# A change to a kernel

A Trainium2 kernel in raw Bass. Each change is traced through the code before it is run; then its result is given, and at the end why.

## The inputs

The reference program's inputs, by name, type and shape:

~~~text
x: float32 [8, 128, 128]
ctx_768: float32 [8, 128, 96]
L0_attn_W_in: float32 [128, 684]
L0_attn_W_out: float32 [256, 128]
L0_attn_dt_bias: float32 [4]
L0_attn_D_param: float32 [4]
L0_attn_Bn_g: float32 [64]
L0_attn_Bn_b: float32 [64]
L0_attn_Cn_g: float32 [64]
L0_attn_Cn_b: float32 [64]
L0_xattn_w_q: float32 [128, 1024]
L0_xattn_w_kv: float32 [96, 2048]
L0_xattn_w_out: float32 [1024, 128]
L0_xattn_b_out: float32 [128]
L0_ffn_w1: float32 [8, 512, 128]
L0_ffn_w2: float32 [8, 128, 256]
L0_ffn_router_w: float32 [8, 128]
L1_attn_W_qkv: float32 [384, 128]
L1_attn_b_qkv: float32 [384]
L1_attn_W_out: float32 [128, 128]
L1_attn_b_out: float32 [128]
L1_xattn_Wq: float32 [128, 1024]
L1_xattn_Wk: float32 [96, 1024]
L1_xattn_Wv: float32 [96, 1024]
L1_xattn_Wo: float32 [1024, 128]
L1_xattn_bo: float32 [128]
L1_xattn_q_down: float32 [128, 32]
L1_xattn_q_up: float32 [32, 1024]
L1_xattn_q_alpha: float32 [1]
L1_xattn_k_down: float32 [96, 32]
L1_xattn_k_up: float32 [32, 1024]
L1_xattn_k_alpha: float32 [1]
L1_xattn_v_down: float32 [96, 32]
L1_xattn_v_up: float32 [32, 1024]
L1_xattn_v_alpha: float32 [1]
L1_xattn_o_down: float32 [1024, 32]
L1_xattn_o_up: float32 [32, 128]
L1_xattn_o_alpha: float32 [1]
L1_xattn_Wk_ipa: float32 [96, 1024]
L1_xattn_Wv_ipa: float32 [96, 1024]
L1_ffn_w_router: float32 [128, 8]
L1_ffn_w_gating: float32 [128, 8]
L1_ffn_w_gate: float32 [8, 128, 512]
L1_ffn_w_up: float32 [8, 128, 512]
L1_ffn_w_down: float32 [8, 512, 128]
~~~

## The kernel

This version passes the check below. Parts that the changes do not touch are left out, as marked.

~~~python
from contextlib import ExitStack
import numpy as np
import concourse.bass as bass
from concourse import mybir
F32 = mybir.dt.float32
BF16 = mybir.dt.bfloat16
F32R = mybir.dt.float32r
ALU = mybir.AluOpType
ACT = mybir.ActivationFunctionType
AX = mybir.AxisListType.X
P = 128
NB = 8
# ... lines 13 to 22 left out
NE = 8
HALF = NB * P // 2
# ... lines 25 to 37 left out
    def wait(self, n=None):
# ... lines 39 to 197 left out
    upper, strict, after = (sb(n, [P, P]) for n in ("upper", "strict", "after"))
# ... lines 199 to 314 left out
class MixSteps:
    NI = NB * IPA
    def __init__(self, pg, ctx, start, last_banks):
        self.pg, self.w, self.start = pg, pg.cross_w[1], start
        (self.alpha_scaled, self.ready, self.read, self.added, self.zeroed, self.norm_order, self.var_ready, self.rstd_ready,
         self.xn_ready) = pg.sems("fl", "alpha_scaled ready read added zeroed norm_order var_ready rstd_ready xn_ready")
# ... lines 321 to 329 left out
        self.counter = {u: start.s_read if u[0] == "S" else self.added if u[0] in "qkvo" else self.read for u in uses}
        self.nth = {u: sum(self.counter[v] is self.counter[u] for v in uses[:i + 1]) for i, u in enumerate(uses)}
        self.before = {u: uses[i - 2] for i, u in enumerate(uses) if i >= 2 and u not in self.own_bank}
# ... lines 333 to 508 left out
    def vector_product(self, dve, c, h):
# ... lines 510 to 515 left out
        self.pg.nc.vector.scalar_tensor_tensor(self.half(c, h), self.bank(u)[0:rows, :], self.alpha[0:rows, m:m + 1], self.half(c, h),
                                               ALU.mult, ALU.add).then_inc(self.added, 1)
# ... lines 518 to 1047 left out
        before = {u: max([count[v] for v in uses[:i] if bank_of(v) == bank_of(u)], default=0) for i, u in enumerate(uses)}
# ... lines 1049 to 1530 left out
        self.before = {(u, b): ([v for v, c in last[:i] if c == b] or [None])[-1] for i, (u, b) in enumerate(last)}
# ... lines 1532 to 2107 left out
class FeedForward:
# ... lines 2109 to 2267 left out
    def tensor(self, pe, last_sum):
        pg, layer, nc, K, FT, EARLY, BK = self.pg, self.layer, self.pg.nc, self.K, self.FT, self.EARLY, self.BK
        PER, TB, F = 2 * FT, HALF // P, FT * P
# ... lines 2271 to 2298 left out
        def output(e, n):
            p = e % 2
            pe.wait_ge(h_done, PER * e + (n + 1) * FT)
            if e:
                pe.wait_ge(x_done, 2 * e - 1 + n)
            elif n:
                pe.wait_ge(lg_read, K)
            for b in range(TB):
                for t in range(FT):
                    mm = nc.tensor.matmul(y_ps[n][:, b * D:(b + 1) * D], h[n][:, t, b * P:(b + 1) * P],
                                          down[p][:, t, :], start=(t == 0), stop=(t == FT - 1))
            mm.then_inc(y_ready, 1)
# ... lines 2311 to 2336 left out
        for n in range(2):
            output(0, n)
        for e in range(1, NE):
# ... lines 2340 to 2350 left out
            for n in range(2):
                output(e, n)
    def scalar(self, act):
        pg, layer, nc, K, FT, EARLY, BK = self.pg, self.layer, self.pg.nc, self.K, self.FT, self.EARLY, self.BK
        PER, TB, F = 2 * FT, HALF // P, FT * P
# ... lines 2356 to 2403 left out
    def vector(self, dve):
        pg, layer, nc, K, FT, EARLY, BK = self.pg, self.layer, self.pg.nc, self.K, self.FT, self.EARLY, self.BK
        PER, TB, F = 2 * FT, HALF // P, FT * P
# ... lines 2407 to 2476 left out
class TransposedFeedForward(FeedForward):
    LAG = 3
    def __init__(self, pg, ctx, side):
        super().__init__(pg, 1, ctx, side)
        (self.d_high, self.d_low, self.high_done, self.split_done, self.out_done, self.scaled, self.added, self.cw_done,
         self.cwt_ready, self.cwt_copied, self.cw_out, self.cw_in_even, self.cw_in_odd, self.turned, self.out_in) = pg.sems("tf", (
            "down_high down_low h_high h_low out_done scaled added weights_done weights_transposed weights_copied "
            "weights_out even_weights_in odd_weights_in turned_back out_in"))
        self.PER, self.N = 2 * self.FT, NE * 2 * self.FT
    def late_buffers(self, ctx, side, o, qk, vo):
        FT, F = self.FT, self.FT * P
# ... lines 2488 to 2545 left out
    def sync(self, sp, early_ready, early_count):
# ... lines 2547 to 2551 left out
        def broadcast(e):
            if e >= 2:
                sp.wait_ge(self.scaled, 2 * e - 2)
            sp.dma_start(self.cw_all[e % 2], cw_dram[e].partition_broadcast(P)).then_inc((self.cw_in_even, self.cw_in_odd)[e % 2], 16)
# ... lines 2556 to 2571 left out
    def gpsimd(self, pool):
        nc, V = self.pg.nc, self.pg.nc.gpsimd
        def add(e, n):
            pool.wait_ge(self.scaled, 2 * e + n + 1)
            if e >= 2:
                pool.wait_ge(self.added, 2 * e + n - 3)
            acc = self.acc[:, HALF * n:HALF * (n + 1)]
            V.tensor_tensor(acc, acc, self.tmp[n], ALU.add).then_inc(self.added, 1)
        self.gpsimd_rstd(pool, NB - 1)
        for b in range(self.EARLY, NB):
            self.gpsimd_low(pool, b, self.late_copied, b - self.EARLY + 1)
        for e in range(1, NE):
            if e >= 2:
                add(e - 1, 0)
            if e + 1 < NE:
                self.weights_low(pool, e + 1)
                self.down_low(pool, e + 1)
            if e >= 2:
                add(e - 1, 1)
    def tensor(self, pe, last_sum):
        pg, nc, K = self.pg, self.pg.nc, self.K
        FT, PER, N, LAG, TB = self.FT, self.PER, self.N, self.LAG, HALF // P
        xs, (dh, dl) = self.xs, self.down_parts
        def hidden(i):
            e, n, t = self.split(i)
            p, cols = e % 2, slice(n * HALF, (n + 1) * HALF)
            if i % PER == 0:
                pe.wait_ge(self.w_low, e + 1)
            for g, ps in enumerate((self.gate_ps[i % 2], self.up_ps[i % 3])):
                if g == 0 and i >= 2:
                    pe.wait_ge(self.act_done, i - 1)
                if g == 1 and i >= 3:
                    pe.wait_ge(self.h_done, i - 2)
                for q, (wp, xp) in enumerate(((self.low, 0), (self.high, 1), (self.high, 0))):
                    mm = nc.tensor.matmul(ps[:, :], wp[p][:, g, t * P:(t + 1) * P], xs[xp][:, cols], start=(q == 0), stop=(q == 2))
            mm.then_inc(self.gu_ready, 1)
        def output(i):
            e, n, t = self.split(i)
            p = e % 2
            if i % PER == 0:
                pe.wait_ge(self.d_low, e + 1)
            if e and t == 0:
                pe.wait_ge(self.scaled, 2 * e - 1 + n)
            pe.wait_ge(self.split_done, i + 1)
            for q, (wp, hp) in enumerate(((dl, self.h_high), (dh, self.h_low), (dh, self.h_high))):
                mm = nc.tensor.matmul(self.y_ps[n][:, :], wp[p][:, t, :], hp[i % 4], start=(t == 0 and q == 0), stop=(t == FT - 1 and q == 2))
            mm.then_inc(self.out_done, 1)
        def logits():
            pe.wait_ge(self.router_in, 16 * K)
            pe.wait_ge(self.late_copied, 2)
            for b in range(NB):
                mm = nc.tensor.matmul(self.lg_ps[:, b * K * NE:(b + 1) * K * NE], self.xt[:, b, :], self.w_router[:, :], start=True, stop=True)
            mm.then_inc(self.lg_ready, 1)
        def transpose_weights(n):
            if n:
                pe.wait_ge(self.cwt_copied, 1)
            else:
                pe.wait_ge(self.cw_done, 1)
            for b in range(TB):
                mm = nc.tensor.transpose(self.cwt_ps[:, b * P:(b + 1) * P], self.cw[:, n * TB + b, :], pg.ident[:, :])
            mm.then_inc(self.cwt_ready, 1)
        def turn_back(m, part):
            b0, n = self.turns[m]
            for b in range(n):
                cols = slice((b0 + b) % TB * P, ((b0 + b) % TB + 1) * P)
                src = self.tmp[b0 // TB][:, cols] if part else self.acc[:, (b0 + b) * P:(b0 + b + 1) * P]
                mm = nc.tensor.matmul(self.turned_ps[m][:, b * P:(b + 1) * P], src, pg.ident[:, :], start=(part == 0 and b == 0),
                                      stop=(part == 1 and b == n - 1))
            return mm
        pe.wait_ge(self.low_ready, TB)
        hidden(0)
        hidden(1)
        pe.wait_ge(last_sum, 4)
        self.tensor_transpose(pe, NB - 2, self.xt_ps[0], self.xt_ready)
        hidden(2)
        pe.wait_ge(self.late_copied, 1)
        self.tensor_transpose(pe, NB - 1, self.xt_ps[1], self.xt_ready)
        hidden(3)
        logits()
        output(0)
        pe.wait_ge(self.low_ready, NB)
        for i in range(4, N):
            hidden(i)
# ... lines 2655 to 2670 stand in the diff
    def scalar(self, act):
        nc, N, PER = self.pg.nc, self.N, self.PER
        s, lg = self.s, self.lg
        def silu(i):
            act.wait_ge(self.gu_ready, i + 1)
            if i >= 4:
                act.wait_ge(self.split_done, i - 3)
            nc.scalar.activation(s[i % 4], self.gate_ps[i % 2][:, :], ACT.Silu).then_inc(self.act_done, 1)
        def high(i):
            act.wait_ge(self.h_done, i + 1)
            if i >= 4:
                act.wait_ge(self.out_done, i - 3)
            nc.scalar.copy(self.h_high[i % 4], s[i % 4]).then_inc(self.high_done, 1)
        def copy_late(b):
            self.scalar_copy(act, b, self.xt_ps[b - self.EARLY], self.xt_ready, b - self.EARLY + 1, self.late_copied)
        def copy_weights(n):
            act.wait_ge(self.cwt_ready, n + 1)
            nc.scalar.copy(self.cw_t[:, n * HALF:(n + 1) * HALF], self.cwt_ps).then_inc(self.cwt_copied, 1)
        silu(0)
        silu(1)
        copy_late(NB - 2)
        silu(2)
        high(0)
        copy_late(NB - 1)
        high(1)
        silu(3)
        high(2)
        for i in range(4, N):
            e, k = i // PER, i % PER
            silu(i)
            high(i - 1)
            if i == 4:
                act.wait_ge(self.sub_done, 1)
                nc.scalar.activation(lg[:, :, :, :], lg[:, :, :, :], ACT.Exp).then_inc(self.e_done, 1)
            if i in (6, 7):
                copy_weights(i - 6)
            if 0 < e < NE - 1 and k == 2:
                self.weights_high(act, e + 1)
            if 0 < e < NE - 1 and k == 4:
                self.down_high(act, e + 1)
        high(N - 1)
    def vector(self, dve):
        pg, V, K, N, FT, PER = self.pg, self.pg.nc.vector, self.K, self.N, self.FT, self.PER
        s, lg, mx, sm, pr, total = self.s, self.lg, self.mx, self.sm, self.pr, self.total
        o = Order(dve, self.order_sem)
        def product(i):
            dve.wait_ge(self.act_done, i + 1)
            V.tensor_tensor(s[i % 4], s[i % 4], self.up_ps[i % 3][:, :], ALU.mult).then_inc(self.h_done, 1)
        def low(i):
            dve.wait_ge(self.high_done, i + 1)
            V.tensor_tensor(self.h_low[i % 4], s[i % 4], self.h_high[i % 4], ALU.subtract).then_inc(self.split_done, 1)
        def scale(e, n):
            cols = slice(HALF * n, HALF * (n + 1))
            dve.wait_ge(self.out_done, PER * e + FT * (n + 1))
            dve.wait_ge((self.cw_in_even, self.cw_in_odd)[e % 2], 16 * (e // 2 + 1))
            if e >= 2:
                dve.wait_ge(self.added, 2 * (e - 2) + n + 1)
            V.tensor_tensor(self.tmp[n] if e else self.acc[:, cols], self.y_ps[n][:, :], self.cw_all[e % 2][:, cols],
                            ALU.mult).then_inc(self.scaled, 1)
        def scale_last():
            dve.wait_ge(self.out_done, N)
            for m in range(2):
                cols = slice(HALF // 2 * m, HALF // 2 * (m + 1))
                V.tensor_tensor(self.tmp[1][:, cols], self.y_ps[1][:, cols], self.cw_all[(NE - 1) % 2][:, HALF:][:, cols],
                                ALU.mult).then_inc(self.scaled, 1)
        def router_shift():
            dve.wait_ge(self.lg_ready, 1)
            src = self.lg_ps.rearrange("p (b k e) -> p b k e", b=NB, k=K)
            for k in range(K):
                V.tensor_scalar(lg[:, :, k, :], src[:, :, k, :], 10.0 if k else 1.0, None, ALU.mult).then_inc(self.lg_read, 1)
            dve.wait_ge(self.lg_read, K)
            o.after(V.tensor_reduce(mx[:, :, :], lg[:, :, :, :], AX, ALU.max))
            V.tensor_tensor(lg[:, :, :, :], lg[:, :, :, :], bc(mx[:, :, :].unsqueeze(3), [P, NB, K, NE]),
                            ALU.subtract).then_inc(self.sub_done, 1)
        def router_weights():
            dve.wait_ge(self.e_done, 1)
            both = pr[:, :, 0, :]
            o.after(V.tensor_reduce(sm[:, :, :], lg[:, :, :, :], AX, ALU.add))
            o.after(V.reciprocal(sm[:, :, :], sm[:, :, :]))
            o.after(V.tensor_tensor(pr[:, :, :, :], lg[:, :, :, :], bc(sm[:, :, :].unsqueeze(3), [P, NB, K, NE]), ALU.mult))
            o.after(V.tensor_tensor(both, both, pr[:, :, 1, :], ALU.mult))
            o.after(V.tensor_reduce(total[:, :], both, AX, ALU.add))
            o.after(V.tensor_scalar(total[:, :], total[:, :], 1e-9, None, ALU.add))
            o.after(V.reciprocal(total[:, :], total[:, :]))
            V.tensor_tensor(self.cw[:, :, :], both, bc(total[:, :].unsqueeze(2), [P, NB, NE]), ALU.mult).then_inc(self.cw_done, 1)
        def add_turned(m):
            b0, n = self.turns[m]
            dve.wait_ge(self.turned, m + 1)
            x = pg.x[:, b0:b0 + n, :].rearrange("p b d -> p (b d)")
            V.tensor_tensor(x, self.turned_ps[m][:, 0:n * P], x, ALU.add).then_inc(self.x_done, 1)
        self.vector_stats(dve, NB - 1)
        product(0)
        self.vector_apply(dve, NB - 1)
        for i in range(1, N):
            if i == N - 1:
                scale(NE - 1, 0)
            product(i)
            if i == 3:
                router_shift()
            low(i - 1)
            if i == 4:
                router_weights()
            if i in (10, 12):
                scale(0, i // 2 - 5)
            if i % FT == FT - 1 and PER + FT < i < N - 1:
                scale(*self.split(i - FT)[0:2])
        low(N - 1)
        add_turned(0)
        scale_last()
        for m in range(1, 3):
            add_turned(m)
def decoder(nc, a, out):
    with ExitStack() as ctx:
        early_ctx, cross0_ctx = ExitStack(), ExitStack()
        pg = Program(nc, ctx, early_ctx, cross0_ctx, a, out)
        with ExitStack() as fold_ctx:
            fold0 = FoldOutputs(pg, fold_ctx)
            setup(pg, fold0)
            ssm = state_space(pg, early_ctx, fold0)
        w0 = pg.cross_w[0]
        w0["q"], w0["k"] = (pg.sbuf(f"c0_{n}", [P if n == "q" else DC, INNER], ctx=cross0_ctx, side="right") for n in "qk")
        start = CrossStart(pg, 0, cross0_ctx, "right")
        state_space_mix(pg, start, *ssm)
        early_ctx.close()
        pg.recycle_sems()
        with ExitStack() as ffn_ctx:
            cross_attention(pg, 0, "right", FeedForward(pg, 0, ffn_ctx, "left"), start)
            cross0_ctx.close()
        image_weights(pg, ctx)
        start = CrossStart(pg, 1, ctx, "left")
        self_attention(pg, start)
        pg.recycle_sems()
        with ExitStack() as ffn_ctx:
            cross_attention(pg, 1, "left", TransposedFeedForward(pg, ffn_ctx, "right"), start)
_INS = [
    'x', 'ctx_768', 'L0_attn_W_in', 'L0_attn_W_out', 'L0_attn_dt_bias', 'L0_attn_D_param', 'L0_attn_Bn_g',
    'L0_attn_Bn_b', 'L0_attn_Cn_g', 'L0_attn_Cn_b', 'L0_xattn_w_q', 'L0_xattn_w_kv', 'L0_xattn_w_out',
    'L0_xattn_b_out', 'L0_ffn_w1', 'L0_ffn_w2', 'L0_ffn_router_w', 'L1_attn_W_qkv', 'L1_attn_b_qkv',
    'L1_attn_W_out', 'L1_attn_b_out', 'L1_xattn_Wq', 'L1_xattn_Wk', 'L1_xattn_Wv', 'L1_xattn_Wo', 'L1_xattn_bo',
    'L1_xattn_q_down', 'L1_xattn_q_up', 'L1_xattn_q_alpha', 'L1_xattn_k_down', 'L1_xattn_k_up',
    'L1_xattn_k_alpha', 'L1_xattn_v_down', 'L1_xattn_v_up', 'L1_xattn_v_alpha', 'L1_xattn_o_down',
    'L1_xattn_o_up', 'L1_xattn_o_alpha', 'L1_xattn_Wk_ipa', 'L1_xattn_Wv_ipa', 'L1_ffn_w_router',
    'L1_ffn_w_gating', 'L1_ffn_w_gate', 'L1_ffn_w_up', 'L1_ffn_w_down'
]
# ... lines 2815 to 2829 left out
~~~

## The check

Each version is built for the chip and then run in the instruction-level simulator with its race detector on. The run must end, and the outputs must be finite and agree with the reference within bounds. A version can fail by a data race, a semaphore race, a deadlock, NaN or inf, wrong values, a read of memory that it has not written, or a refusal by the build. The simulator fills memory that was never written with NaN and refuses most reads of bytes that still belong to an earlier tile.

## Change 1, to the kernel above

~~~diff
--- before.py
+++ after.py
@@ -2655,16 +2655,16 @@
             output(i - LAG)
             if i in (6, 7):
                 transpose_weights(i - 6)
+        output(N - 3)
         pe.wait_ge(self.added, 2 * (NE - 2) - 1)
         turn_back(0, 0)
-        output(N - 3)
         pe.wait_ge(self.scaled, 2 * NE - 1)
         turn_back(0, 1).then_inc(self.turned, 1)
-        output(N - 2)
+        for i in range(N - 2, N):
+            output(i)
         pe.wait_ge(self.added, 2 * (NE - 2))
         for m in range(1, 3):
             turn_back(m, 0)
-        output(N - 1)
         for m in range(1, 3):
             pe.wait_ge(self.scaled, 2 * NE - 1 + m)
             turn_back(m, 1).then_inc(self.turned, 1)
~~~

### Trace

1. The diff, hunk by hunk.
 - `output(N - 3)` moves above `pe.wait_ge(self.added, 2 * (NE - 2) - 1)` and `turn_back(0, 0)`. It touches `y_ps[1]`, `h_high`/`h_low` and `out_done`.
 - `output(N - 2)` becomes the first trip of a loop over N-2, N-1, still after `turn_back(0, 1)`.
 - `output(N - 1)` moves above `pe.wait_ge(self.added, 2 * (NE - 2))` and the part-0 calls `turn_back(1, 0)`, `turn_back(2, 0)`. It touches `y_ps[1]` and `out_done`; those calls touch `acc` and `turned_ps[1..2]`.

2. Numbers. NE = 8, so the waits are `added` 11, `scaled` 15, `added` 12, `scaled` 16 and 17. FT is not printed. FT = 3 would make `output(6)`, at i = 9, wait for the first scale, which the vector queue issues only after `product(10)`; that would hang, so FT is at least 4. With FT = 4 as example, PER = 8 and N = 64.

3. Does moving `output(61)` up hang anything? It waits `split_done` 62, from `low(61)`, which the vector engine issues at i = 62. That needs `high(61)`, whose wait is `out_done` 58, given by `output(57)`. None of this needs `turn_back`. Its t is FT-3, nonzero, so there is no `scaled` wait and no start flag. This closes with `pe.wait_ge(self.split_done, i + 1)`.

4. Can the tail hang elsewhere? `scaled` 15 comes from `scale(7, 0)` at vector i = 63, which needs `out_done` 60 (`output(59)`, already issued) and `added` 11. `add(6, 0)` needs `scaled` 13, issued by the vector engine at i = 55. `output(63)` waits `split_done` 64, from `low(63)`, which precedes `add_turned(0)` on the vector queue. `scale_last` waits `out_done` 64, now available sooner. No cycle appears.

5. PSUM accumulation. The group in `y_ps[1]` opens at t = 0 and closes at t = FT-1 in both orders. The `turned_ps` layout is left out, but every part-0 write keeps or gains predecessors: `turn_back(0, 0)` follows one more output, and `turn_back(1, 0)` follows `output(63)`. Could `turned_ps[1]` or `[2]` be `y_ps[1]`? The earlier order opened them before `output(N - 1)` accumulated there, so a passing kernel cannot have shared that bank.

6. What did the moved wait guard? Its direct purpose is `turn_back(1, 0)` reading `acc` after `add(6, 1)`, and that read still follows the wait. Formerly it also preceded `output(N - 1)`, hence the last `out_done` increment. Who relies on `out_done` N? `scale_last`: `dve.wait_ge(self.out_done, N)`, then two writes to `self.tmp[1][:, cols]`.

7. Who else uses `tmp[1]`? On gpsimd, at e = 7, `add(6, 1)` does `V.tensor_tensor(acc, acc, self.tmp[n], ALU.add)` with n = 1 and raises `added` to 12. Ordinary `scale(e, n)` has `dve.wait_ge(self.added, 2 * (e - 2) + n + 1)`; for (7, 1) that would be 12. `scale_last` has no such wait. Before the change the chain was: `add(6, 1)` completes, `added` = 12, the tensor queue passes, `output(63)`, `out_done` = 64, `scale_last` writes. That chain is now cut.

8. Is there another path to 12 on the vector queue? `scale(7, 0)` waits `added` 11, which is `add(6, 0)`. `add_turned(0)` waits `turned` 1, from `turn_back(0, 1)`, which follows waits of `added` 11 and `scaled` 15 only. `low(63)` follows `high_done` 64, whose scalar waits are `h_done` 64 and `out_done` 60; neither carries `added` 12. `output(62)` and `output(63)` wait only on `split_done`. All vector waits before `scale_last` stop at 11.

9. Does gpsimd program order help? `add(6, 1)` comes after `add(6, 0)`, so 11 says nothing about its finishing. Per the Trainium skill's architecture overview, engines run in parallel and synchronise only through semaphores. The write to `tmp[1]` by the vector engine and the read by gpsimd are therefore unordered. A detector working from order needs no actual overlap.

10. The remaining reads hold: `turn_back(1, 1)` and `turn_back(2, 1)` wait `scaled` 16 and 17 for the `tmp[1]` halves, and `turn_back(0, 1)` waits `scaled` 15 for `tmp[0]`. Increments and thresholds are otherwise unchanged, and no new operand appears.

11. Weighing. The one fault is a write-after-read on `tmp[1]`: `scale_last` against `add(6, 1)`, missing from the semaphore order on every schedule. Wrong values would need actual overlap and rank behind it. The forecast is that the race detector reports a data race.

Verdict before the run: it fails with a data race (chance of passing: 5 in 100).

### Result

The version failed with a data race.

~~~text
RaceCondition: Single-core race (core 0)
WRITE(sb_ca1_qt0) without proper synchronization with prior op READ(sb_ca1_qt0) which is Pool instruction #308, but this WRITE is only synchronized with Pool instructions through #307.
Prior Instruction I-5913 :  PL TensorTensor wait:S[tf_added]>=10 out=[dt.float32@sb_ca1_vo1_set+512:[[2080, 128], [1, 512]]] in=[dt.float32@sb_ca1_vo1_set+512:[[2080, 128], [1, 512]], dt.float32@sb_ca1_qt0_set+512:[[1024, 128], [1, 512]]] op=AluOpType.add  update:S[tf_added]++1
Current Instruction I-9319 : DVE TensorTensor wait:S[tf_out_done]>=64 out=[dt.float32@sb_ca1_qt0_set+512:[[1024, 128], [1, 256]]] in=[dt.float32@bank1_set:[[512, 128], [1, 256]], dt.float32@sb_ca1_vo0_set+1536:[[2080, 128], [1, 256]]] op=AluOpType.mult  update:S[tf_scaled]++1
~~~

## Trying a fix

Step 7 of the trace found this fault: `sb_ca1_qt0` is `tmp[1]`, Pool #308 (I-5913, `tf_added` >= 10) is `add(6, 1)`, and I-9319 (`tf_out_done` >= 64) is the first write of `scale_last`, covered only to #307. That write must itself wait for `added` 12.

~~~diff
--- before.py
+++ after.py
@@ -2730,4 +2730,5 @@
         def scale_last():
             dve.wait_ge(self.out_done, N)
+            dve.wait_ge(self.added, 2 * (NE - 2))
             for m in range(2):
                 cols = slice(HALF // 2 * m, HALF // 2 * (m + 1))
~~~

The wait for `added` 12 orders both writes of `scale_last` after `add(6, 1)` has read `tmp[1]`. The six experts 1 to 6 give exactly 12 increments. `add(6, 1)` needs `scaled` 14, supplied before `scale_last` on the vector queue, and `added` 10, supplied by `add(5, 1)` earlier on gpsimd, so no cycle appears. The reordered tensor calls keep their own waits. A second hidden fault in the left-out bank layout is the small remaining risk. Chance of passing: 95 in 100.

The patched version passed the check.

The pass confirms that the missing order on `tmp[1]` was the fault; the patched version was not run on a chip. The wait cures it and keeps every moved line. What it gives up is any overlap of `scale_last` with `add(6, 1)`, which the shared buffer forbids anyway. The wait for 12 could instead stand before `output(N - 1)` on the tensor queue, which would take back part of the change.

## Why change 1 failed

A write must be ordered after another engine's earlier read of the same bytes. Before the change, the tensor queue's wait for `added` 12 ahead of `output(N - 1)` carried that order into the last `out_done`. A chip is exposed too: the Trainium skill's architecture overview calls unsynced access to the same memory a real hazard. A late add could take products of expert 7 for those of expert 6; how often was not run.

The trace in hindsight. Steps 7 and 8 decided it, and both hold: the first followed the order through the tensor queue to the `tmp[1]` write, and the second closed the other vector paths at 11.

Step 2 took FT = 4 as an example; the printed `wait:S[tf_out_done]>=64` confirms N = 64, so FT = 4. Step 5 rested on the left-out `turned_ps` layout and inferred from the passing order that it does not share the bank of `y_ps[1]`. The patched version keeps the moved outputs and passes, which settles that doubt and the hang doubts of steps 3 and 4 for the simulator only. The trace named no second fault, and the run showed none.

To carry over. When instructions are moved ahead of a semaphore wait on the same queue, follow their increments to every engine that waits on them, directly or through other engines. Check whether it relied on the bypassed wait to know that another engine had finished reading or writing bytes that it overwrites, or writing bytes that it reads. If no other path gives that order, add a wait that does.
